# A change to a kernel

A Trainium2 kernel in raw Bass. Each change is traced through the code before it is run; then its result is given, and at the end why.

## The inputs

From the reference program:

~~~python
kernel_name = 'mk_xattn_ffn_d1_seqx_r8_53b102'
~~~

The reference program's inputs, by name, type and shape:

~~~text
x: float32 [32, 64, 512]
ctx_4096: float32 [32, 64, 512]
L0_xattn_Wq: float32 [512, 64]
L0_xattn_Wk: float32 [512, 64]
L0_xattn_Wv: float32 [512, 64]
L0_xattn_Wo: float32 [64, 512]
L0_xattn_bo: float32 [64]
L0_xattn_g: float32 [1, 64, 1]
L0_ffn_gamma: float32 [512]
L0_ffn_beta: float32 [512]
L0_ffn_w1: float32 [512, 512]
L0_ffn_b1: float32 [512]
L0_ffn_w3: float32 [512, 512]
L0_ffn_b3: float32 [512]
~~~

## The kernel

This version passes the check below. Parts that the changes do not touch are left out, as marked.

~~~python
from contextlib import ExitStack
import concourse.bass as bass
from concourse import mybir
F32 = mybir.dt.float32
F32R = mybir.dt.float32r
BF16 = mybir.dt.bfloat16
U32 = mybir.dt.uint32
I32 = mybir.dt.int32
ALU = mybir.AluOpType
ACT = mybir.ActivationFunctionType
AX = mybir.AxisListType.X
P = 128
EPS = 1e-5
QMAX = 127.0
MAGIC = 12582912.0
RSQRT_SEED = float(0x5F3759DF)
CONST_P = ["ident", "ident1", "hsel", "hsel1", "hsel2", "M0", "M0a", "M0b", "M1", "M1a", "M1b", "A0", "A1", "cT0", "cT1",
           "cA0", "cA1", "cA2", "cA3"]
CONST_V = ["r0", "r1", "r2", "r3", "identb", "magic", "neg_magic",
           "q_hi", "q_hi2", "q_lo", "q_sel", "k_hi", "k_hi2", "k_lo0", "k_lo1", "woT", "A_even", "A_odd"]
PREP_V = ["bn", "aggr"]
PREP_A = ["ctx_hi", "qn", "q_hi"]
PREP_P = ["ctx_lo", "q_lo"]
RES_V = ["x1", "bn", "aggr", "x1g"]
RSQRT_V = ["w_norm", "w_res", "w_prep", "shift", "seed"] + [f"{s}{i}" for i in range(3) for s in ("sq", "half", "y")] + ["nmr"]
Z_V = ["zb", "amax", "s", "inv"]
MM1_V = ["u", "ub"]
MM2_V = ["amax", "s", "inv", "f"]
MM1_A = ["quant", "hT"]
MM2_A = ["gelu", "quant", "hT"]
MM_T = ["hT", "mm"]
FW_V = ["amax0", "amax1", "amax2", "amax3", "s", "inv"]
FW_T = ["T0", "T1", "T2", "T3", "scale"]
S3_V = ["rz", "m0", "m1"]
S4_P = [f"{s}{i}" for i in range(2) for s in ("t1_", "t2_", "t3_", "y_")]
def lin(t, a, c):
    if isinstance(t, int) and t == 0:
        return c
    assert c >= 0
    return t * a + c
def of_group(t, g, per, n):
    return lin(t, 2 * per, g * per + n)
def of_batch(t, b, per, n):
    return lin(t, 4 * per, b * per + n)
def of_pair(t, g, per, n):
    return lin(t, per, (g // 2) * per + n)
def wait(eng, sem, value):
    if isinstance(value, int) and value <= 0:
        return
    eng.wait_ge(sem, value)
def held(eng, value):
    return value if isinstance(value, int) else eng.compute_val(value)
def xattn_ffn_kernel(nc, x, ctx, Wq, Wk, Wv, Wo, bo, g, gamma, beta, w1, b1, w3, b3, out):
    NB, C, N = x.shape
    HID = Wq.shape[0]
    H = HID // C
    NG = NB // 2
    NJ = N // P
    NP = HID // P
    FO = w1.shape[0] // P
    assert 2 * C == P and N == 512 and HID == 512 and FO == NJ
    GUARD = 64
    KQ, KK = GUARD + H, GUARD + 1
    S1_BANK = (0, 0, 1, 0, 1, 1, 0, 1)
    MW = P + 2
    with ExitStack() as es:
        def sb(name, shape, dt=F32):
            return es.enter_context(nc.sbuf_tensor(name, shape, dt))
        def ps(name, shape=(P, 512)):
            return es.enter_context(nc.psum_tensor(name, list(shape), F32))
        def sem(name):
            return es.enter_context(nc.semaphore(name))
        xg = x.rearrange("(g b) c n -> g (b c) n", b=2)
        cg = ctx.rearrange("(g b) c n -> g (b c) n", b=2)
        og = out.rearrange("(g b) c n -> g (b c) n", b=2)
        ident, identb = sb("ident", [P, P]), sb("identb", [P, P], BF16)
        hsel = sb("hsel", [P, HID])
        wraw = sb("wraw", [P, 3, NP, C])
        wo_raw = sb("wo_raw", [C, HID])
        woT = sb("woT", [P, NP, C])
        wqS, wkS = sb("wqS", [P, HID], F32R), sb("wkS", [P, HID], F32R)
        wqA = sb("wqA", [KQ, HID], F32R)
        wkA = [sb(f"wkA{i}", [KK, HID], F32R) for i in range(2)]
        Aext = sb("Aext", [KK, H, C + 1])
        boB, g8 = sb("boB", [P, C]), sb("g8", [P, 1])
        gammaB, betaB = sb("gammaB", [P, N]), sb("betaB", [P, N])
        b1B, b3B = sb("b1B", [P, N]), sb("b3B", [P, N])
        magic = sb("magic", [P, 2])
        fw_am, fw_s, fw_inv = (sb(name, [P, 2, FO]) for name in ("fw_am", "fw_s", "fw_inv"))
        wT = [sb(f"wT{i}", [P, NJ, N], BF16) for i in range(2)]
        swB = [sb(f"swB{i}", [P, N]) for i in range(2)]
        xin, cin = [sb(f"xin{i}", [P, N]) for i in range(2)], [sb(f"cin{i}", [P, N]) for i in range(2)]
        qn = sb("qn", [P, N])
        q_hi, q_lo = sb("q_hi", [P, N], F32R), sb("q_lo", [P, N], F32R)
        c_hi, c_lo = sb("c_hi", [P, N], F32R), sb("c_lo", [P, N], F32R)
        qS, cS = [sb(f"qS{i}", [P, N], F32R) for i in range(4)], [sb(f"cS{i}", [P, N], F32R) for i in range(4)]
# ... lines 97 to 100 left out
        FFN_COL, PREP_COL = 8, 9
# ... lines 102 to 108 left out
        V = [sb(f"V{i}", [P, 2, H, C]) for i in range(2)]
        fw_raw = [e[:, :, :] for e in Eq[2:4]]
        t1, t2, t3 = sb("t1", [P, 2, 4, C]), sb("t2", [P, 2, 2, C]), sb("t3", [P, 2, C])
        Y = [sb(f"Y{i}", [P, NJ, 2, C]) for i in range(2)]
# ... lines 113 to 124 left out
        A = [ps(f"A{i}") for i in range(2)]
        B = [ps(f"B{i}") for i in range(2)]
        U = [ps(f"U{i}") for i in range(2)]
        Gb = ps("Gb")
        X = ps("X")
        ld_attn, ld_ffn, ld_w = sem("ld_attn"), sem("ld_ffn"), [sem("ld_w1"), sem("ld_w3")]
        const_pool, const_t, const_v = sem("const_pool"), sem("const_t"), sem("const_v")
        fw_v, fw_q, fw_a, fw_t = sem("fw_v"), sem("fw_q"), sem("fw_a"), sem("fw_t")
        x_in, c_in = [sem(f"x_in{i}") for i in range(2)], [sem(f"c_in{i}") for i in range(2)]
        xr_in = [sem(f"xr_in{i}") for i in range(2)]
        stored = [sem(f"stored{i}") for i in range(2)]
# ... lines 136 to 148 left out
        def group_at(t, gr, steps, name):
            return of_group(t, gr, len(steps), steps.index(name) + 1)
        def batch_at(t, b, steps, name):
            return of_batch(t, b, len(steps), steps.index(name) + 1)
        def rsqrt_at(t, k, name):
            return group_at(t, k + 2, RSQRT_V, name)
        LOOP = 6
        RAMP_IN, RAMP_OUT = range(0, LOOP), range(NG - 2, NG + 5)
        TURNS = (NG - 2 - LOOP) // 2
        def whole(eng, iteration):
            for k in RAMP_IN:
                iteration(0, k)
            with eng.Fori(0, TURNS) as t:
                iteration(t, LOOP)
                iteration(t, LOOP + 1)
            for k in RAMP_OUT:
                iteration(0, k)
        def straight(t):
            return isinstance(t, int)
        def is_group(t, gr):
            return not straight(t) or 0 <= gr < NG
        def is_batch(t, b):
            return not straight(t) or 0 <= b < NB
        def last_group(t, gr):
            return straight(t) and gr == NG - 1
        def own_bank(t, gr):
            return straight(t) and gr >= NG - 3
        def ffn_bank(t, gr, i):
            return A[1 - i] if own_bank(t, gr) else X
        block = es.enter_context(nc.Block())
        @block.sync
        def _(sp):
            def attention_constants():
                for i, w in enumerate((Wq, Wk, Wv)):
                    sp.dma_start(wraw[:, i], w.rearrange("(p q) c -> q p c", q=P)).then_inc(ld_attn, 16)
                sp.dma_start(wo_raw[:, :], Wo).then_inc(ld_attn, 16)
            def ffn_constants():
                sp.dma_start(boB[:, :], bo.rearrange("(a c) -> a c", a=1).broadcast_to((P, C))).then_inc(ld_ffn, 16)
                for h in range(2):
                    sp.dma_start(g8[h * C:(h + 1) * C, :], g[0]).then_inc(ld_ffn, 16)
                for dst, src in ((gammaB, gamma), (betaB, beta), (b1B, b1), (b3B, b3)):
                    sp.dma_start(dst[:, :], src.rearrange("(a n) -> a n", a=1).broadcast_to((P, N))).then_inc(ld_ffn, 16)
            def iteration(t, k):
                if k >= 0 and is_group(t, k + 2):
                    wait(sp, prep_a, group_at(t, k, PREP_A, "q_hi"))
                    sp.dma_start(xin[k % 2][:, :], xg[lin(t, 2, k + 2)]).then_inc(x_in[k % 2], 16)
                if is_group(t, k - 2):
                    wait(sp, res_v, group_at(t, k - 4, RES_V, "x1"))
                    sp.dma_start(xr[k % 2][:, :], xg[lin(t, 2, k - 2)]).then_inc(xr_in[k % 2], 16)
                if is_group(t, k + 1):
                    gr = k + 1
                    moves = (("ctx_lo", c_hi, c_lo, cS, cA, c_moved), ("q_lo", q_hi, q_lo, qS, qA, q_moved))
                    split = {m[0]: held(sp, group_at(t, gr, PREP_P, m[0])) for m in moves}
                    used = [held(sp, of_batch(t, 2 * gr - 4 + h, 8, 8)) for h in range(2)]
                    for step, hi, lo, stack, aux, moved in moves:
                        wait(sp, prep_p, split[step])
                        for h in range(2):
                            wait(sp, s2_logits, used[h])
                            buf, rows = (2 * gr + h) % 4, slice(h * C, (h + 1) * C)
                            for dst, src in ((stack[buf][0:C, :], hi), (stack[buf][C:P, :], lo), (aux[buf][0:C, :], hi)):
                                sp.dma_start(dst.bitcast(F32), src[rows, :].bitcast(F32)).then_inc(moved[gr % 2], 16)
                if is_group(t, k - 5):
                    wait(sp, out_p, of_group(t, k - 5, 1, 1))
                    sp.dma_start(og[lin(t, 2, k - 5)], fo[(k - 5) % 2][:, :]).then_inc(stored[(k - 5) % 2], 16)
                if k >= 0 and is_group(t, k + 2):
                    transposed, split = held(sp, of_group(t, k, 1, 1)), held(sp, group_at(t, k, PREP_P, "ctx_lo"))
                    wait(sp, ctxT_t, transposed)
                    wait(sp, prep_p, split)
                    sp.dma_start(cin[k % 2][:, :], cg[lin(t, 2, k + 2)]).then_inc(c_in[k % 2], 16)
            for gr in range(2):
                sp.dma_start(xin[gr][:, :], xg[gr]).then_inc(x_in[gr], 16)
                sp.dma_start(cin[gr][:, :], cg[gr]).then_inc(c_in[gr], 16)
                if gr == 0:
                    attention_constants()
            for i, w in enumerate((w1, w3)):
                sp.dma_start(fw_raw[i], w.rearrange("(p q) n -> q p n", q=P)).then_inc(ld_w[i], 16)
            iteration(0, -1)
            ffn_constants()
            whole(sp, iteration)
            for s in stored:
                sp.wait_ge(s, 16 + 16 * NG // 2)
        @block.gpsimd
        def _(pool):
            pool.memset(ident[:, :], 0.0).then_inc(const_pool, 1)
            pool.wait_ge(const_pool, 1)
            pool.affine_select(out=ident[:, :], in_=ident[:, :], compare_op=ALU.not_equal, fill=1.0, base=0,
                               pattern=[[-1, P]], channel_multiplier=1).then_inc(const_pool, 1)
            pool.memset(hsel[:, :], 1.0).then_inc(const_pool, 1)
            pool.wait_ge(const_pool, 3)
            pool.affine_select(out=hsel[:, :], in_=hsel[:, :], compare_op=ALU.is_ge, fill=0.0, base=C * GUARD,
                               pattern=[[1, HID]], channel_multiplier=-C).then_inc(const_pool, 1)
            pool.wait_ge(const_pool, 4)
            pool.affine_select(out=hsel[:, :], in_=hsel[:, :], compare_op=ALU.is_ge, fill=0.0, base=C - 1 - C * GUARD,
                               pattern=[[-1, HID]], channel_multiplier=C).then_inc(const_pool, 1)
            def ended(name):
                pool.wait_ge(const_pool, CONST_P.index(name) + 1)
            for i in range(2):
                ended(("hsel2", "M0b")[i])
                pool.memset(Mblk[i][:, :, :], 0.0).then_inc(const_pool, 1)
                ended(f"M{i}")
                pool.memset(Mblk[i][0:C, :, P:P + 1], 1.0).then_inc(const_pool, 1)
# ... lines 250 to 264 left out
            def prep(t, gr):
                pool.wait_ge(prep_a, group_at(t, gr, PREP_A, "ctx_hi"))
                wait(pool, c_moved[(gr - 1) % 2], of_pair(t, gr - 1, 96, 96))
                pool.tensor_tensor(c_lo[:, :], cin[gr % 2][:, :], c_hi[:, :].bitcast(F32), ALU.subtract).then_inc(prep_p, 1)
                pool.wait_ge(prep_a, group_at(t, gr, PREP_A, "q_hi"))
                wait(pool, q_moved[(gr - 1) % 2], of_pair(t, gr - 1, 96, 96))
                pool.tensor_tensor(q_lo[:, :], qn[:, :], q_hi[:, :].bitcast(F32), ALU.subtract).then_inc(prep_p, 1)
            def heads(t, b, hf):
                v, gr = V[hf], b // 2
                def at(name):
                    return batch_at(t, b, S4_P, f"{name}_{hf}")
# ... lines 276 to 286 left out
            def residual(t, gr):
                pool.wait_ge(res_v, group_at(t, gr, RES_V, "x1"))
                wait(pool, out_p, of_group(t, gr - 2, 1, 1))
                pool.tensor_tensor(x1b[gr % 2][:, :], x1[:, :], b3B[:, :], ALU.add).then_inc(x1b_p, 1)
            def normalise(t, gr):
                pool.wait_ge(rsqrt_v, rsqrt_at(t, gr + 2, "y2"))
                wait(pool, yT_t, of_group(t, gr - 1, 1, 1))
                pool.tensor_tensor(yn[:, :, :], Y[gr % 2][:, :, :, :].rearrange("p j b c -> p (j b) c"),
                                   ry[:, 0:8].rearrange("p (a b) -> p a b", b=1).broadcast_to((P, 8, C)),
                                   ALU.mult).then_inc(yn_p, 1)
            def iteration(t, k):
                if straight(t) and k == 1:
                    pool.wait_ge(ld_ffn, 16 * 7)
                if is_group(t, k - 3):
                    normalise(t, k - 3)
                if is_batch(t, 2 * k - 4):
                    heads(t, 2 * k - 4, 1)
                if is_group(t, k + 1):
                    prep(t, k + 1)
                if is_group(t, k - 5):
                    gf = k - 5
                    pool.wait_ge(mm2_v, group_at(t, gf, MM2_V, "f"))
                    wait(pool, stored[gf % 2], of_pair(t, gf, 16, 16))
                    pool.tensor_tensor(fo[gf % 2][:, :], f[:, :], x1b[gf % 2][:, :], ALU.add).then_inc(out_p, 1)
                if is_batch(t, 2 * k - 3):
                    heads(t, 2 * k - 3, 0)
                if is_group(t, k - 3):
                    residual(t, k - 3)
                if is_batch(t, 2 * k - 3):
                    heads(t, 2 * k - 3, 1)
                if is_batch(t, 2 * k - 2):
                    heads(t, 2 * k - 2, 0)
            iteration(0, -2)
            iteration(0, -1)
            whole(pool, iteration)
        @block.scalar
        def _(act):
            def k_row(t, b):
                act.wait_ge(krow_ready, of_batch(t, b, 1, 1))
                wait(act, s2_logits, of_batch(t, b - 2, 8, 4))
                act.activation(wkA[b % 2][GUARD:KK, :], A[0][GUARD:KK, :], ACT.Copy).then_inc(krow_copied, 1)
            def q_rows(t, b):
                act.wait_ge(qrow_ready, of_batch(t, b, 1, 1))
                wait(act, s2_logits, of_batch(t, b - 4, 8, 8))
                act.activation(qA[b % 4][GUARD:KQ, :], A[1][GUARD:KQ, :], ACT.Copy).then_inc(qrow_copied, 1)
            def exp(t, b, n):
                dst = Ek[b % 2][:, n, :] if n < 4 else Eq[b % 4][:, n - 4, :]
                act.wait_ge(s2_logits, of_batch(t, b, 8, n + 1))
                if n == 0:
                    wait(act, gt_ready, of_batch(t, b - 2, 1, 1))
                if n == 4:
                    wait(act, u_ready, of_batch(t, b - 4, 8, 8))
                act.activation(dst, B[n % 2][:, :], ACT.Exp).then_inc(s2_exp, 1)
            def quantise(i, src, done):
                act.activation(qz[:, i, :], src, ACT.Identity, bias=magic[:, 0:1], scale=inv[:, i:i + 1]).then_inc(done, 1)
            def transposed(i, bank, done):
                act.activation(hT[:, i].rearrange("p j r -> p (j r)"), bank[:, :], ACT.Identity,
                               bias=magic[:, 1:2]).then_inc(done, 1)
            def ffn_weight_rows(i, p):
                if p == 0:
                    act.wait_ge(const_v, CONST_V.index("magic") + 1)
                    act.wait_ge(fw_v, (i + 1) * len(FW_V))
                act.activation(fw_raw[i][:, p, :], fw_raw[i][:, p, :], ACT.Identity, bias=magic[:, 0:1],
                               scale=fw_inv[:, i, p:p + 1]).then_inc(fw_q, 1)
            def ffn_weight_part(i, c):
                step = i * len(FW_T) + c + 1
                bank = U[(step - 1) % 2]
                act.wait_ge(fw_t, step)
                if c < NJ:
                    act.activation(wT[i][:, c, :], bank[:, :], ACT.Identity, bias=magic[:, 1:2]).then_inc(fw_a, 1)
                else:
                    act.activation(swB[i][:, :], bank[:, :], ACT.Copy).then_inc(fw_a, 1)
            def quantise_z(t, gr):
                act.wait_ge(z_v, group_at(t, gr, Z_V, "inv"))
                quantise(0, zb[:, :], mm1_a)
            def transposed_z(t, gr):
                act.wait_ge(mm1_t, group_at(t, gr, MM_T, "hT"))
                transposed(0, ffn_bank(t, gr, 0), mm1_a)
            def gelu(t, gr):
                act.wait_ge(mm1_v, group_at(t, gr, MM1_V, "ub"))
                act.activation(h2[:, :], ub[:, :], ACT.Gelu).then_inc(mm2_a, 1)
            def even_slot(t, k, n):
# ... lines 369 to 374 left out
                if n == 1 and is_group(t, gp):
                    act.wait_ge(c_in[gp % 2], of_pair(t, gp, 16, 16))
                    wait(act, c_moved[(gp - 1) % 2], of_pair(t, gp - 1, 96, 96))
                    act.activation(c_hi[:, :], cin[gp % 2][:, :], ACT.Copy).then_inc(prep_a, 1)
                if n == 2 and is_group(t, g2) and not last_group(t, g2):
                    quantise_z(t, g2)
                if n == 3 and is_group(t, gp):
                    act.wait_ge(rsqrt_v, rsqrt_at(t, gp - 2, "nmr"))
                    wait(act, prep_p, group_at(t, gp - 1, PREP_P, "q_lo"))
                    act.activation(qn[:, :], xin[gp % 2][:, :], ACT.Identity, bias=nmr[:, 0:1],
                                   scale=ry[:, PREP_COL:PREP_COL + 1]).then_inc(prep_a, 1)
                if n == 4 and is_group(t, gp):
                    wait(act, q_moved[(gp - 1) % 2], of_pair(t, gp - 1, 96, 96))
                    act.activation(q_hi[:, :], xin[gp % 2][:, :], ACT.Identity, bias=nmr[:, 0:1],
                                   scale=ry[:, PREP_COL:PREP_COL + 1]).then_inc(prep_a, 1)
                if n == 5 and is_group(t, g2) and not last_group(t, g2):
# ... lines 391 to 403 left out
                if n == 3 and is_group(t, g2) and not last_group(t, g2):
                    gelu(t, g2)
                if n == 0 and last_group(t, g2 + 1):
                    quantise_z(t, g2 + 1)
                if n == 2 and last_group(t, g2 + 1):
                    transposed_z(t, g2 + 1)
                if n == 6 and is_group(t, g2):
                    act.wait_ge(mm2_v, group_at(t, g2, MM2_V, "inv"))
                    quantise(1, h2[:, :], mm2_a)
            def iteration(t, k):
                for h, extras in ((0, even_slot), (1, odd_slot)):
                    b1_, b2_, b3_ = (2 * k + h - d for d in range(3))
                    for n in range(8):
                        if n == 5 and is_batch(t, b1_):
                            k_row(t, b1_)
                        if is_batch(t, b2_):
                            exp(t, b2_, n)
                            if n == 0:
                                q_rows(t, b2_)
                        if n == 2 and is_batch(t, b3_):
                            act.wait_ge(gt_ready, of_batch(t, b3_, 1, 1))
                            wait(act, m_ready, of_batch(t, b3_ - 1, 1, 1))
                            act.activation(GTs[:, :], Gb[0:KK, :], ACT.Copy).then_inc(gt_copied, 1)
                        extras(t, k, n)
                        if straight(t) and 2 * k + h in (0, 1) and n >= 4:
                            ffn_weight_rows(h, n - 4)
                        if straight(t) and 2 * k + h in (1, 2) and n >= 3:
                            ffn_weight_part(2 * k + h - 1, n - 3)
            iteration(0, -2)
            iteration(0, -1)
            whole(act, iteration)
        @block.vector
        def _(dve):
            def const(name, ins):
                ins.then_inc(const_v, 1)
            def ffn_weight_max(i, p):
                if p == 0:
                    dve.wait_ge(ld_w[i], 16)
                dve.tensor_reduce(fw_am[:, i, p:p + 1], fw_raw[i][:, p, :], AX, ALU.max,
                                  apply_absolute_value=True).then_inc(fw_v, 1)
            def ffn_weight_scales(i):
                base = i * len(FW_V)
                dve.wait_ge(fw_v, base + FO)
                dve.tensor_scalar(fw_s[:, i, :], fw_am[:, i, :], 1.0 / QMAX, 1e-8, ALU.mult, ALU.max).then_inc(fw_v, 1)
                dve.wait_ge(fw_v, base + FO + 1)
                dve.reciprocal(fw_inv[:, i, :], fw_s[:, i, :]).then_inc(fw_v, 1)
            def constants():
                dve.wait_ge(const_pool, CONST_P.index("hsel2") + 1)
                const("identb", dve.tensor_copy(identb[:, :], ident[:, :]))
                const("magic", dve.memset(magic[:, 0:1], MAGIC))
                const("neg_magic", dve.memset(magic[:, 1:2], -MAGIC))
                for i, (S, lows) in enumerate(((wqS, [wqA]), (wkS, wkA))):
                    dve.wait_ge(const_t, i + 1)
                    const("hi", dve.tensor_copy(S[0:C, :], A[i][0:C, :]))
                    const("hi2", dve.tensor_copy(S[C:P, :], A[i][0:C, :]))
                    dve.wait_ge(const_v, CONST_V.index("q_hi" if i == 0 else "k_hi") + 1)
                    for lo in lows:
                        const("lo", dve.tensor_tensor(lo[0:C, :], A[i][0:C, :], S[0:C, :].bitcast(F32), ALU.subtract))
                    if i == 0:
                        const("q_sel", dve.tensor_copy(wqA[GUARD:KQ, :], hsel[GUARD:KQ, :]))
                dve.wait_ge(const_t, 3)
                const("woT", dve.tensor_copy(woT[:, :, :], B[0][:, 0:NP * C].rearrange("p (q c) -> p q c", q=NP)))
                for p in range(FO):
                    ffn_weight_max(0, p)
                ffn_weight_scales(0)
                dve.wait_ge(const_t, 4)
                dve.wait_ge(const_pool, len(CONST_P))
                for i in range(2):
                    const("A_h", dve.tensor_scalar(Aext[0:C, i::2, 0:C], U[i][0:C, 0:NP * C].rearrange("p (q c) -> p q c", q=NP),
                                                   float(C) ** -0.5, None, ALU.mult))
            def rsqrt(t, k, *names):
                for name in names:
                    if not name.startswith("w_"):
                        dve.wait_ge(rsqrt_v, rsqrt_at(t, k, RSQRT_V[RSQRT_V.index(name) - 1]))
                    if name == "w_norm":
                        if is_group(t, k - 2):
                            dve.wait_ge(norm_v, of_group(t, k - 2, 1, 1))
                        ins = dve.tensor_scalar(rw[:, 0:8], n2[:, :], 1e-24, None, ALU.max)
                    elif name == "w_res":
                        if is_group(t, k - 3):
                            dve.wait_ge(res_v, group_at(t, k - 3, RES_V, "aggr"))
                        ins = dve.tensor_scalar(rw[:, FFN_COL:FFN_COL + 1], fmv[:, 1:2], 1.0 + EPS, EPS * EPS,
                                                ALU.mult, ALU.add)
                    elif name == "w_prep":
                        if is_group(t, k + 2):
                            dve.wait_ge(prep_v, group_at(t, k + 2, PREP_V, "aggr"))
                        ins = dve.tensor_scalar(rw[:, PREP_COL:PREP_COL + 1], pmv[:, 1:2], EPS, None, ALU.add)
                    elif name == "shift":
                        if is_group(t, k + 1):
                            wait(dve, prep_a, group_at(t, k + 1, PREP_A, "q_hi"))
                        if is_group(t, k - 3):
                            dve.wait_ge(yn_p, of_group(t, k - 3, 1, 1))
                        ins = dve.tensor_scalar(ry[:, :].bitcast(U32), rw[:, :].bitcast(U32), 1, None,
                                                ALU.logical_shift_right)
                    elif name == "seed":
                        ins = dve.tensor_scalar(ry[:, :].bitcast(I32), ry[:, :].bitcast(I32), -1.0, RSQRT_SEED,
                                                ALU.mult, ALU.add)
                    elif name.startswith("sq"):
                        ins = dve.tensor_tensor(rt[:, :], ry[:, :], ry[:, :], ALU.mult)
                    elif name.startswith("half"):
                        ins = dve.scalar_tensor_tensor(rt[:, :], rt[:, :], -0.5, rw[:, :], ALU.mult, ALU.mult)
                    elif name.startswith("y"):
                        ins = dve.scalar_tensor_tensor(ry[:, :], rt[:, :], 1.5, ry[:, :], ALU.add, ALU.mult)
                    else:
                        ins = dve.scalar_tensor_tensor(nmr[:, :], pmv[:, 0:1], -1.0, ry[:, PREP_COL:PREP_COL + 1],
                                                       ALU.mult, ALU.mult)
                    ins.then_inc(rsqrt_v, 1)
            def maximum(t, b, n):
                bank = A[S1_BANK[n]]
                dve.wait_ge(s1_logits, of_batch(t, b, 8, n + 1))
                if n < 4:
                    if n == 0:
                        wait(dve, krow_ready, of_batch(t, b - 2, 1, 1))
                    dve.tensor_reduce(nmk[b % 2][:, n:n + 1], bank[:, :], AX, ALU.max, negate=True).then_inc(s1_max, 1)
                else:
                    if n == 4:
                        wait(dve, qrow_ready, of_batch(t, b - 2, 1, 1))
                    dve.tensor_reduce(nmq[b % 2][:, n - 4, :], bank[:, :].rearrange("p (h d) -> p h d", h=H), AX,
                                      ALU.max, negate=True).then_inc(s1_max, 1)
            def m_normalise(t, b):
                dve.wait_ge(m_ready, of_batch(t, b, 1, 1))
                wait(dve, s3_v, batch_at(t, b - 1, S3_V, "m1"))
                m = Gb[:, 0:NP * (C + 1)].rearrange("p (q c) -> p q c", q=NP)
                dve.reciprocal(rz[:, :], m[:, :, C]).then_inc(s3_v, 1)
                dve.wait_ge(s3_v, batch_at(t, b, S3_V, "rz"))
                wait(dve, u_ready, of_batch(t, b - 2, 8, 8))
                for h in range(2):
                    rows = slice(h * C, (h + 1) * C)
                    dve.tensor_tensor(Mblk[b % 2][rows, :, rows], m[rows, :, 0:C],
                                      rz[rows, :].rearrange("p (q a) -> p q a", a=1).broadcast_to((C, NP, C)),
                                      ALU.mult).then_inc(s3_v, 1)
            def sums_inverse(t, b, n):
                uu = U[n % 2][:, 0:2 * MW].rearrange("p (q c) -> p q c", q=2)
                dve.wait_ge(u_ready, of_batch(t, b, 8, n + 1))
                dve.reciprocal(rs[n % 2][:, :, :], uu[:, :, P:MW]).then_inc(u_recip, 1)
            def divide(t, b, n):
                j, pp = n // 2, n % 2
                uu = U[pp][:, 0:2 * MW].rearrange("p (q c) -> p q c", q=2)
                dve.wait_ge(u_recip, of_batch(t, b, 8, n + 1))
                if n % 4 == 0:
                    wait(dve, s4_p, batch_at(t, b - 1, S4_P, f"t1_{j // 2}"))
                dve.tensor_tensor(V[j // 2][:, j % 2, 4 * pp:4 * pp + 4, :].rearrange("p (q h) c -> p q h c", q=2),
                                  uu[:, :, 0:P].rearrange("p q (h c) -> p q h c", h=2),
                                  rs[pp][:, :, :].rearrange("p q (h a) -> p q h a", a=1).broadcast_to((P, 2, 2, C)),
                                  ALU.mult).then_inc(u_used, 1)
            def ffn_row_scale(done, at, i, src, *names):
                for name in names:
# ... lines 551 to 554 left out
                    elif name == "s":
                        dve.wait_ge(done, at("amax"))
                        ins = dve.tensor_scalar(sc[:, i:i + 1], am[:, i:i + 1], 1.0 / QMAX, 1e-8, ALU.mult, ALU.max)
                    else:
                        dve.wait_ge(done, at("s"))
                        ins = dve.reciprocal(inv[:, i:i + 1], sc[:, i:i + 1])
                    ins.then_inc(done, 1)
            def ffn_product(i, bank, dst, done):
                dve.scalar_tensor_tensor(dst, bank[:, :], sc[:, i:i + 1], swB[i][:, :], ALU.mult, ALU.mult).then_inc(done, 1)
            def ffn_z(t, gr):
                dve.wait_ge(rsqrt_v, rsqrt_at(t, gr + 3, "y2"))
                dve.wait_ge(res_v, group_at(t, gr, RES_V, "x1g"))
                wait(dve, mm1_a, group_at(t, gr - 1, MM1_A, "quant"))
                dve.scalar_tensor_tensor(zb[:, :], x1g[:, :], ry[:, FFN_COL:FFN_COL + 1], betaB[:, :], ALU.mult,
                                         ALU.add).then_inc(z_v, 1)
            def ffn_product1(t, gr):
                dve.wait_ge(mm1_t, group_at(t, gr, MM_T, "mm"))
                wait(dve, mm2_a, group_at(t, gr - 1, MM2_A, "quant"))
                ffn_product(0, ffn_bank(t, gr, 0), u[:, :], mm1_v)
            def ffn_bias1(t, gr):
                dve.wait_ge(mm1_v, group_at(t, gr, MM1_V, "u"))
                dve.tensor_tensor(ub[:, :], u[:, :], b1B[:, :], ALU.add).then_inc(mm1_v, 1)
            def even_slot(t, k, n, place):
                g1, g2, g3 = k - 3, k - 4, k - 5
                def at1(name):
                    return group_at(t, g1, RES_V, name)
                def at2(name):
                    return group_at(t, g2, Z_V, name)
# ... lines 583 to 593 left out
                if last_group(t, g1) and (n, place) == (6, 2):
                    rsqrt(t, k, *RSQRT_V)
                if (n, place) == (1, 2) and is_group(t, g3):
                    dve.wait_ge(mm2_t, group_at(t, g3, MM_T, "mm"))
# ... lines 598 to 617 left out
            def odd_slot(t, k, n, place):
                g0, g2, gp = k - 2, k - 4, k + 2
                def at2(name):
                    return group_at(t, g2, MM2_V, name)
                if is_group(t, gp):
                    if (n, place) == (0, 2):
                        dve.wait_ge(x_in[gp % 2], of_pair(t, gp, 16, 16))
                        dve.bn_stats(pst[:, :], xin[gp % 2][:, :]).then_inc(prep_v, 1)
                    if (n, place) == (1, 1):
                        dve.wait_ge(prep_v, group_at(t, gp, PREP_V, "bn"))
# ... lines 628 to 639 left out
                if last_group(t, g2 + 1):
                    if (n, place) == (0, 2):
                        ffn_z(t, g2 + 1)
                        for name in Z_V[1:]:
                            ffn_row_scale(z_v, lambda step: group_at(t, g2 + 1, Z_V, step), 0, zb[:, :], name)
                    if (n, place) == (6, 2):
                        ffn_product1(t, g2 + 1)
                        ffn_bias1(t, g2 + 1)
                if (n, place) == (4, 1) and is_group(t, g0):
                    dve.wait_ge(square_a, of_group(t, g0, 1, 1))
                    dve.tensor_reduce(n2[:, :], sq[:, :, :], AX, ALU.add).then_inc(norm_v, 1)
                if not straight(t) or k == -2 or 0 <= k < NG + 2:
                    rsqrt(t, k, *{(4, 2): ("w_norm", "w_res", "w_prep"), (5, 0): ("shift",), (5, 1): ("seed",), (5, 2): ("sq0",),
                                  (6, 0): ("half0",), (6, 1): ("y0",), (6, 2): ("sq1",), (7, 0): ("half1",), (7, 1): ("y1",),
                                  (7, 2): ("sq2", "half2", "y2", "nmr")}.get((n, place), ()))
            def iteration(t, k):
                for h, extras in ((0, even_slot), (1, odd_slot)):
                    b1_, b3_, b4_ = (2 * k + h - d for d in (0, 2, 3))
                    for n in range(8):
                        late = n in (1, 5, 6)
                        if not late and is_batch(t, b1_):
                            maximum(t, b1_, n)
                        if n == 4 and is_batch(t, b3_):
                            m_normalise(t, b3_)
                        extras(t, k, n, 0)
                        if is_batch(t, b4_):
                            sums_inverse(t, b4_, n)
                        extras(t, k, n, 1)
                        if is_batch(t, b4_):
                            divide(t, b4_, n)
                        if late and is_batch(t, b1_):
                            maximum(t, b1_, n)
                        extras(t, k, n, 2)
                        if straight(t) and k == 0 and h == 0:
                            if n < 4:
                                rsqrt(t, -1, *RSQRT_V[4 * n:4 * n + 4])
                            else:
                                ffn_weight_max(1, n - 4)
                        if straight(t) and k == 0 and h == 1 and n == 0:
                            ffn_weight_scales(1)
                if straight(t) and k == 0:
                    dve.wait_ge(ld_ffn, 16 * 7)
                    dve.tensor_scalar(g8[:, :], g8[:, :], float(C) ** 0.5, None, ALU.mult).then_inc(const_v, 1)
                    dve.wait_ge(const_v, len(CONST_V) + 1)
            for i, cols in enumerate((rw, pmv, fmv, n2)):
                const(f"r{i}", dve.memset(cols[:, :], 1.0))
            dve.wait_ge(const_v, 4)
            iteration(0, -2)
            constants()
            iteration(0, -1)
            whole(dve, iteration)
        @block.tensor
        def _(pe):
            pe.wait_ge(ld_attn, 16 * 4)
            pe.wait_ge(const_pool, 2)
            for i in range(2):
                for p in range(NP):
                    last = pe.transpose(A[i][0:C, p * P:(p + 1) * P], wraw[:, i, p, :], ident[:, :])
                last.then_inc(const_t, 1)
            for p in range(NP):
                last = pe.transpose(B[0][:, p * C:(p + 1) * C], wo_raw[:, p * P:(p + 1) * P], ident[0:C, 0:C])
            last.then_inc(const_t, 1)
            pe.wait_ge(const_v, CONST_V.index("woT") + 1)
            for h in range(2):
                rows = slice(h * C, (h + 1) * C)
                for p in range(NP):
                    last = pe.matmul(U[h][0:C, p * C:(p + 1) * C], wraw[rows, 2, p, :], woT[rows, p, :],
                                     start=True, stop=True)
            last.then_inc(const_t, 1)
            pe.wait_ge(const_v, CONST_V.index("k_lo1") + 1)
            pe.wait_ge(const_pool, len(CONST_P))
            def guard_logits(t, b, n):
                s, cols, gr = b % 4, slice(n % 4 * P, (n % 4 + 1) * P), b // 2
                if n == 0:
                    wait(pe, s1_max, of_batch(t, b - 1, 8, 7))
                elif n == 2:
                    wait(pe, qrow_copied, of_batch(t, b - 1, 1, 1))
                elif n == 6:
                    pe.wait_ge(krow_copied, of_batch(t, b, 1, 1))
                else:
                    pe.wait_ge(s1_max, of_batch(t, b, 8, {1: 1, 3: 2, 4: 3, 5: 5, 7: 6}[n]))
                if b % 2 == 0 and n % 4 == 0:
                    moved = (c_moved, q_moved)[n // 4]
                    pe.wait_ge(moved[gr % 2], of_pair(t, gr, 96, 96))
                lhsT, rhs = (wkS[:, cols], cS[s][:, :]) if n < 4 else (qS[s][:, cols], wqS[:, :])
                pe.matmul(A[S1_BANK[n]][:, :], lhsT, rhs, start=True, stop=True).then_inc(s1_logits, 1)
            def k_row(t, b):
                pe.wait_ge(s1_max, of_batch(t, b, 8, 4))
                for p in range(NP):
                    last = pe.matmul(A[0][GUARD:KK, p * P:(p + 1) * P], nmk[b % 2][:, p:p + 1], identb[:, :],
                                     start=True, stop=True)
                last.then_inc(krow_ready, 1)
            def q_rows(t, b):
                pe.wait_ge(s1_max, of_batch(t, b, 8, 8))
                for j in range(NJ):
                    last = pe.matmul(A[1][GUARD:KQ, j * P:(j + 1) * P], nmq[b % 2][:, j, :], identb[:, :],
                                     start=True, stop=True)
                last.then_inc(qrow_ready, 1)
            def logits(t, b, n):
                s, cols = b % 4, slice(n % 4 * P, (n % 4 + 1) * P)
# ... lines 740 to 743 left out
                if n < 4:
                    pe.matmul(bank, cS[s][:, cols], wkS[:, :], start=True, stop=False)
                    last = pe.matmul(bank, cA[s][:, cols], wkA[b % 2][:, :], start=False, stop=True)
                else:
                    pe.matmul(bank, wqS[:, cols], qS[s][:, :], start=True, stop=False)
                    last = pe.matmul(bank, wqA[:, cols], qA[s][:, :], start=False, stop=True)
                last.then_inc(s2_logits, 1)
            def kv(t, b, j):
                gr = b // 2
                if j == 0:
                    wait(pe, s3_v, batch_at(t, b - 1, S3_V, "m1"))
                    pe.wait_ge(ctxT_a, of_group(t, gr, 1, 1))
                pe.wait_ge(s2_exp, of_batch(t, b, 8, j + 1))
                last = pe.matmul(Gb[0:KK, :], cT[gr % 2][:, j, b % 2, :], Ek[b % 2][:, j, :], start=j == 0, stop=j == NJ - 1)
                if j == NJ - 1:
                    last.then_inc(gt_ready, 1)
            def m_rows(t, b):
                pe.wait_ge(gt_copied, of_batch(t, b, 1, 1))
                for h in range(H):
                    lo, col = h % 2 * C, h // 2 * (C + 1)
                    last = pe.matmul(Gb[lo:lo + C, col:col + C + 1], GTs[:, h * C:(h + 1) * C], Aext[:, h, :],
                                     start=True, stop=True)
                last.then_inc(m_ready, 1)
            def attend(t, b, n):
                j, pp = n // 2, n % 2
                if n == 0:
                    if straight(t) and b == 0:
                        pe.wait_ge(fw_a, 2 * len(FW_T))
                    pe.wait_ge(s3_v, batch_at(t, b, S3_V, "m1"))
                    pe.wait_ge(s2_exp, of_batch(t, b, 8, 8))
                wait(pe, u_used, of_batch(t, b, 8, n - 1))
                for q in range(2):
                    last = pe.matmul(U[pp][:, q * MW:(q + 1) * MW], Eq[b % 4][:, 2 * pp + q, j * P:(j + 1) * P],
                                     Mblk[b % 2][:, 2 * pp + q, :], start=True, stop=True)
                last.then_inc(u_ready, 1)
            def ffn_transpose(i, bank, done):
                for c in range(NJ):
                    last = pe.transpose(bank[:, c * P:(c + 1) * P], qz[:, i, c * P:(c + 1) * P], ident[:, :])
                last.then_inc(done, 1)
            def ffn_matmul(i, bank, done):
                for c in range(NJ):
                    last = pe.matmul(bank[:, :], hT[:, i, c, :], wT[i][:, c, :], start=c == 0, stop=c == NJ - 1)
                last.then_inc(done, 1)
            def ffn_weight_part(i, c):
                step = i * len(FW_T) + c
                bank = U[step % 2]
                if step == 0:
                    pe.wait_ge(const_v, len(CONST_V))
                wait(pe, fw_a, step - 1)
                if c < NJ:
                    pe.wait_ge(fw_q, (i + 1) * FO)
                    for p in range(FO):
                        last = pe.transpose(bank[:, p * P:(p + 1) * P], fw_raw[i][:, p, c * P:(c + 1) * P], ident[:, :])
                else:
                    for p in range(FO):
                        last = pe.matmul(bank[:, p * P:(p + 1) * P], fw_s[:, i, p:p + 1].broadcast_to((P, P)), ident[:, :],
                                         start=True, stop=True)
                last.then_inc(fw_t, 1)
            def even_slot(t, k, n):
                g1, g2, g3 = k - 3, k - 4, k - 5
# ... lines 804 to 806 left out
                if n == 2 and is_group(t, g1):
                    if own_bank(t, g3):
                        pe.wait_ge(res_v, group_at(t, g1 - 1, RES_V, "x1"))
                    elif is_group(t, g3):
                        pe.wait_ge(mm2_v, group_at(t, g3, MM2_V, "f"))
                    else:
                        pe.wait_ge(ctxT_a, of_group(t, k - 1, 1, 1))
                    pe.wait_ge(yn_p, of_group(t, g1, 1, 1))
                    for j in range(NJ):
                        last = pe.transpose(X[:, j * P:(j + 1) * P], yn[:, 2 * j:2 * j + 2, :].rearrange("p b c -> p (b c)"),
                                            ident[:, :])
                    last.then_inc(yT_t, 1)
                if n == 4 and is_group(t, g2) and not last_group(t, g2):
                    if own_bank(t, g2 - 1):
# ... lines 821 to 828 left out
            def odd_slot(t, k, n):
                g2 = k - 4
                if n == 0 and is_group(t, k):
                    pe.wait_ge(c_in[k % 2], of_pair(t, k, 16, 16))
                    if is_group(t, k - 4):
                        pe.wait_ge(mm1_v, group_at(t, k - 4, MM1_V, "u"))
                    elif k == 3:
                        pe.wait_ge(res_v, group_at(t, k - 3, RES_V, "x1"))
                    else:
                        wait(pe, ctxT_a, of_group(t, k - 1, 1, 1))
                    for j in range(NJ):
                        last = pe.transpose(X[:, j * P:(j + 1) * P], cin[k % 2][:, j * P:(j + 1) * P], ident[:, :])
                    last.then_inc(ctxT_t, 1)
                if last_group(t, g2 + 1):
                    if n == 1:
# ... lines 844 to 849 left out
                if n == 7 and is_group(t, g2):
# ... lines 851 to 857 left out
                    ffn_transpose(1, ffn_bank(t, g2, 1), mm2_t)
            def iteration(t, k):
                for h, extras in ((0, even_slot), (1, odd_slot)):
                    b1_, b2_, b3_, b4_ = (2 * k + h - d for d in range(4))
                    for n in range(8):
                        late = n in (1, 5, 6)
                        if not late and is_batch(t, b1_):
                            guard_logits(t, b1_, n)
                        if n == 4 and is_batch(t, b3_):
                            m_rows(t, b3_)
                        if is_batch(t, b4_):
                            attend(t, b4_, n)
                        if is_batch(t, b2_):
                            logits(t, b2_, n)
                        if late and is_batch(t, b1_):
                            guard_logits(t, b1_, n)
                        if n == 0 and is_batch(t, b2_):
                            q_rows(t, b2_)
                        if n == 4 and is_batch(t, b1_):
                            k_row(t, b1_)
                        if n in (0, 2) and is_batch(t, b3_):
                            kv(t, b3_, 2 + n // 2)
                        if n in (5, 7) and is_batch(t, b2_):
                            kv(t, b2_, n // 2 - 2)
                        extras(t, k, n)
                        if straight(t) and 2 * k + h in (1, 2) and 2 <= n < 2 + len(FW_T):
                            ffn_weight_part(2 * k + h - 1, n - 2)
            iteration(0, -2)
            iteration(0, -1)
            whole(pe, iteration)
_INS = ["x", "ctx_4096", "L0_xattn_Wq", "L0_xattn_Wk", "L0_xattn_Wv", "L0_xattn_Wo", "L0_xattn_bo", "L0_xattn_g",
        "L0_ffn_gamma", "L0_ffn_beta", "L0_ffn_w1", "L0_ffn_b1", "L0_ffn_w3", "L0_ffn_b3"]
def kernel(**inputs):
# ... lines 891 to 895 left out
    for name in _INS:
        a = _np.ascontiguousarray(inputs[name])
        arrays[f"in_{name}"] = a
        args.append(nc.dram_tensor(f"in_{name}", a.shape, mybir.dt.from_np(a.dtype), kind="ExternalInput").ap())
    shape = arrays["in_x"].shape
    args.append(nc.dram_tensor("out_0", shape, F32, kind="ExternalOutput").ap())
# ... lines 902 to 905 left out
~~~

## The check

Each version is built for the chip and then run in the instruction-level simulator with its race detector on. The run must end, and the outputs must be finite and agree with the reference within bounds. A version can fail by a data race, a semaphore race, a deadlock, NaN or inf, wrong values, a read of memory that it has not written, or a refusal by the build. The simulator fills memory that was never written with NaN and refuses most reads of bytes that still belong to an earlier tile. The race detector takes semaphore waits and drains, with what follows from them, as order. Queue order serves between TensorE's matmuls and transposes, except in the row-tile case below; on another engine it does not order a compute instruction's write after an earlier compute instruction's read, whatever the distance. It also counts as data races, when nothing orders them, two engines on one PSUM bank and 32-partition quadrant, reads included; two matmuls from different row tiles of one tiling mode into one bank and quadrant; and two Pool instructions in which different Q7 cores both read or both write the same 16 partitions, the cores being counted from each operand's start partition. A wait on an engine's compute instruction covers its earlier compute instructions. Most reads of SBUF or PSUM bytes last written under another tensor's name are refused, padding included.

## Change 1, to the kernel above

~~~diff
--- before.py
+++ after.py
@@ -17,7 +17,7 @@
 CONST_P = ["ident", "ident1", "hsel", "hsel1", "hsel2", "M0", "M0a", "M0b", "M1", "M1a", "M1b", "A0", "A1", "cT0", "cT1",
            "cA0", "cA1", "cA2", "cA3"]
 CONST_V = ["r0", "r1", "r2", "r3", "identb", "magic", "neg_magic",
-           "q_hi", "q_hi2", "q_lo", "q_sel", "k_hi", "k_hi2", "k_lo0", "k_lo1", "woT", "A_even", "A_odd"]
+           "k_hi", "k_hi2", "k_lo0", "k_lo1", "q_hi", "q_hi2", "q_lo", "q_sel", "woT", "A_even", "A_odd"]
 PREP_V = ["bn", "aggr"]
 PREP_A = ["ctx_hi", "qn", "q_hi"]
 PREP_P = ["ctx_lo", "q_lo"]
@@ -188,6 +188,9 @@
                     sp.dma_start(g8[h * C:(h + 1) * C, :], g[0]).then_inc(ld_ffn, 16)
                 for dst, src in ((gammaB, gamma), (betaB, beta), (b1B, b1), (b3B, b3)):
                     sp.dma_start(dst[:, :], src.rearrange("(a n) -> a n", a=1).broadcast_to((P, N))).then_inc(ld_ffn, 16)
+            def first_loads(gr):
+                sp.dma_start(xin[gr][:, :], xg[gr]).then_inc(x_in[gr], 16)
+                sp.dma_start(cin[gr][:, :], cg[gr]).then_inc(c_in[gr], 16)
             def iteration(t, k):
                 if k >= 0 and is_group(t, k + 2):
                     wait(sp, prep_a, group_at(t, k, PREP_A, "q_hi"))
@@ -207,6 +210,8 @@
                             buf, rows = (2 * gr + h) % 4, slice(h * C, (h + 1) * C)
                             for dst, src in ((stack[buf][0:C, :], hi), (stack[buf][C:P, :], lo), (aux[buf][0:C, :], hi)):
                                 sp.dma_start(dst.bitcast(F32), src[rows, :].bitcast(F32)).then_inc(moved[gr % 2], 16)
+                        if k == -1 and step == "ctx_lo":
+                            first_loads(1)
                 if is_group(t, k - 5):
                     wait(sp, out_p, of_group(t, k - 5, 1, 1))
                     sp.dma_start(og[lin(t, 2, k - 5)], fo[(k - 5) % 2][:, :]).then_inc(stored[(k - 5) % 2], 16)
@@ -215,14 +220,11 @@
                     wait(sp, ctxT_t, transposed)
                     wait(sp, prep_p, split)
                     sp.dma_start(cin[k % 2][:, :], cg[lin(t, 2, k + 2)]).then_inc(c_in[k % 2], 16)
-            for gr in range(2):
-                sp.dma_start(xin[gr][:, :], xg[gr]).then_inc(x_in[gr], 16)
-                sp.dma_start(cin[gr][:, :], cg[gr]).then_inc(c_in[gr], 16)
-                if gr == 0:
-                    attention_constants()
+            first_loads(0)
+            attention_constants()
+            iteration(0, -1)
             for i, w in enumerate((w1, w3)):
                 sp.dma_start(fw_raw[i], w.rearrange("(p q) n -> q p n", q=P)).then_inc(ld_w[i], 16)
-            iteration(0, -1)
             ffn_constants()
             whole(sp, iteration)
             for s in stored:
@@ -425,8 +427,9 @@
                             wait(act, m_ready, of_batch(t, b3_ - 1, 1, 1))
                             act.activation(GTs[:, :], Gb[0:KK, :], ACT.Copy).then_inc(gt_copied, 1)
                         extras(t, k, n)
-                        if straight(t) and 2 * k + h in (0, 1) and n >= 4:
-                            ffn_weight_rows(h, n - 4)
+                        if straight(t) and 2 * k + h == 1:
+                            for p in ((0, 1), (2, 3))[n] if n < 2 else (n - 4,) if n >= 4 else ():
+                                ffn_weight_rows(n // 4, p)
                         if straight(t) and 2 * k + h in (1, 2) and n >= 3:
                             ffn_weight_part(2 * k + h - 1, n - 3)
             iteration(0, -2)
@@ -452,20 +455,17 @@
                 const("identb", dve.tensor_copy(identb[:, :], ident[:, :]))
                 const("magic", dve.memset(magic[:, 0:1], MAGIC))
                 const("neg_magic", dve.memset(magic[:, 1:2], -MAGIC))
-                for i, (S, lows) in enumerate(((wqS, [wqA]), (wkS, wkA))):
+                for i, (S, lows) in enumerate(((wkS, wkA), (wqS, [wqA]))):
                     dve.wait_ge(const_t, i + 1)
                     const("hi", dve.tensor_copy(S[0:C, :], A[i][0:C, :]))
                     const("hi2", dve.tensor_copy(S[C:P, :], A[i][0:C, :]))
-                    dve.wait_ge(const_v, CONST_V.index("q_hi" if i == 0 else "k_hi") + 1)
+                    dve.wait_ge(const_v, CONST_V.index("k_hi" if i == 0 else "q_hi") + 1)
                     for lo in lows:
                         const("lo", dve.tensor_tensor(lo[0:C, :], A[i][0:C, :], S[0:C, :].bitcast(F32), ALU.subtract))
-                    if i == 0:
+                    if i == 1:
                         const("q_sel", dve.tensor_copy(wqA[GUARD:KQ, :], hsel[GUARD:KQ, :]))
                 dve.wait_ge(const_t, 3)
                 const("woT", dve.tensor_copy(woT[:, :, :], B[0][:, 0:NP * C].rearrange("p (q c) -> p q c", q=NP)))
-                for p in range(FO):
-                    ffn_weight_max(0, p)
-                ffn_weight_scales(0)
                 dve.wait_ge(const_t, 4)
                 dve.wait_ge(const_pool, len(CONST_P))
                 for i in range(2):
@@ -670,13 +670,12 @@
                         if late and is_batch(t, b1_):
                             maximum(t, b1_, n)
                         extras(t, k, n, 2)
-                        if straight(t) and k == 0 and h == 0:
-                            if n < 4:
-                                rsqrt(t, -1, *RSQRT_V[4 * n:4 * n + 4])
-                            else:
-                                ffn_weight_max(1, n - 4)
-                        if straight(t) and k == 0 and h == 1 and n == 0:
-                            ffn_weight_scales(1)
+                        if straight(t) and k == 0 and h == 0 and n < 4:
+                            rsqrt(t, -1, *RSQRT_V[4 * n:4 * n + 4])
+                        if straight(t) and k == 0 and n // 4 != h:
+                            ffn_weight_max(h, n % 4)
+                        if straight(t) and k == 0 and n == (7, 3)[h]:
+                            ffn_weight_scales(h)
                 if straight(t) and k == 0:
                     dve.wait_ge(ld_ffn, 16 * 7)
                     dve.tensor_scalar(g8[:, :], g8[:, :], float(C) ** 0.5, None, ALU.mult).then_inc(const_v, 1)
@@ -694,7 +693,7 @@
             pe.wait_ge(const_pool, 2)
             for i in range(2):
                 for p in range(NP):
-                    last = pe.transpose(A[i][0:C, p * P:(p + 1) * P], wraw[:, i, p, :], ident[:, :])
+                    last = pe.transpose(A[i][0:C, p * P:(p + 1) * P], wraw[:, 1 - i, p, :], ident[:, :])
                 last.then_inc(const_t, 1)
             for p in range(NP):
                 last = pe.transpose(B[0][:, p * C:(p + 1) * C], wo_raw[:, p * P:(p + 1) * P], ident[0:C, 0:C])
@@ -706,7 +705,7 @@
                     last = pe.matmul(U[h][0:C, p * C:(p + 1) * C], wraw[rows, 2, p, :], woT[rows, p, :],
                                      start=True, stop=True)
             last.then_inc(const_t, 1)
-            pe.wait_ge(const_v, CONST_V.index("k_lo1") + 1)
+            pe.wait_ge(const_v, CONST_V.index("q_sel") + 1)
             pe.wait_ge(const_pool, len(CONST_P))
             def guard_logits(t, b, n):
                 s, cols, gr = b % 4, slice(n % 4 * P, (n % 4 + 1) * P), b // 2
~~~

### Trace

**Step 1. Hunks in order.**
- `CONST_V`: the four `k_*` names move ahead of the four `q_*` names. Indices count `const_v`.
- SP: `first_loads(gr)` is defined (xin, cin, x_in, c_in).
- SP `iteration`: at `k == -1`, after the "ctx_lo" moves, `first_loads(1)` is issued.
- SP prologue: group 0 loads, attention constants, `iteration(0, -1)`, then w1/w3 into `fw_raw` (ld_w).
- Scalar: `ffn_weight_rows` for both weights now sits in slot 2k+h == 1 (fw_raw, fw_q).
- Vector `constants`: k is unpacked from A[0], q from A[1]; the maxima and scales of weight 0 leave.
- Vector `iteration`: both weights' maxima and scales run in k == 0 (fw_am, fw_s, fw_inv, fw_v).
- Tensor: `wraw[:, 1 - i]` goes into A[i]; the wait name becomes "q_sel".

**Step 2. const_v counts.** Vector emits r0..r3 (1 to 4), identb 5, magic 6, neg_magic 7. Loop i=0 has S=wkS: hi 8, hi2 9, then a wait on `CONST_V.index("k_hi") + 1` = 8, lo 10, lo 11. Loop i=1 has S=wqS: hi 12, hi2 13, a wait on index("q_hi")+1 = 12, lo 14, `if i == 1` q_sel 15. Then woT 16, A_even 17, A_odd 18. The list gives k_hi 7, k_lo1 10, q_hi 11, q_sel 14, woT 15. Each "lo" reads `S[0:C, :]`, written by "hi", and the waits at 8 and 12 cover exactly that. Counts and names agree.

**Step 3. Do the swapped banks hold the right weights?** wraw is filled in the order (Wq, Wk, Wv). For i=0 the tensor engine transposes `wraw[:, 1, p, :]`, Wk, into A[0], and const_t becomes 1; for i=1, Wq into A[1], const_t 2. Vector waits `const_t, i + 1` and copies A[0] into wkS and both wkA, A[1] into wqS and wqA. All of wraw is behind `ld_attn` 64. The values are right.

**Step 4. Can a guard logit overwrite A before vector has read it?** The tensor engine waits const_v for woT (16), then for q_sel (15), before `guard_logits`. The last vector reads of A[0] and A[1] are counts 11 and 14. The 16 covers both, as well as the B[0] read for woT and the q_sel write of wqA. The old name k_lo1 would now be only 11, but the new wait names the last one. Ordered.

**Step 5. Does SP at k == -1 close a cycle?** `iteration(0, -1)` has gr = 0. `used` is of_batch(0, -4+h, 8, 8), at most -16, so `wait` returns. It waits prep_p for ctx_lo of group 0 = 1. Pool's `prep(0, 0)` runs in its own iteration -1 and needs ctx_hi of group 0 on scalar, which needs `c_in[0]` 16, loaded first. Then group 1 is loaded. The q_lo moves need prep_p 2, hence scalar's q_hi, hence nmr of group 0, `rsqrt_at(t, -2, "nmr")`, which vector produces in its iteration -2 from xin[0]. None of this needs group 1 or the FFN weights.

Scalar's line fixing gp is left out. If gp is k+1, group 0 is split at k = -1. If it is k+2, group 0 is split at k = -2, and group 1's ctx_hi needs only c_in[1] and c_moved[0], both posted without further scalar work. Neither reading blocks.

**Step 6. Who needs group 1?** Vector's odd slot at k = -1 has gp = 1: `x_in[1]` >= of_pair(0,1,16,16) = 16. This now arrives after ctx_lo of group 0. That result depended on neither vector's constants nor its iteration -1, so vector merely stalls. Each of x_in[1] and c_in[1] still receives one first increment of 16; the next DMA to those buffers is at SP k = 1, behind q_hi and the ctxT_t wait. Inside the Fori k is 6 or 7, so the extra load is issued once. The 96 increments of moved[0] keep their number.

**Step 7. Vector k == 0 loops.** `n // 4 != h`: for h=0, n = 4..7 gives ffn_weight_max(0, 0..3); for h=1, n = 0..3 gives ffn_weight_max(1, 0..3). Scales are at h=0 n=7 and h=1 n=3, each after its own fourth maximum. fw_v: 1-4, s 5, inv 6; 7-10, s 11, inv 12. `base + FO` = 4 and 10, then 5 and 11. Same order as the counters expect. p == 0 waits ld_w[i] 16. Those loads follow SP's iteration -1, which by step 5 needs nothing of vector k = 0. The four rsqrt slices at h=0 n<4 are unchanged and cover all 15 names.

**Step 8. Scalar slot 1.** n=0: weight 0 rows 0, 1; n=1: rows 2, 3; n=2, 3: none; n=4..7: `n // 4` = 1, rows 0..3. fw_q counts 4 then 8, as `(i + 1) * FO` expects. At n=0 the wait is fw_v 6, from vector h=0 n=7; at n=4 it is fw_v 12, from vector h=1 n=3.

Does it deadlock? Vector h=0 n=7 needs s1_logits 8 of batch 0, which needs krow_copied 1, given by scalar at h=0 n=5. Scalar no longer stops in slot 0 on weights. Vector h=1 n=3 needs s1_logits 12, from tensor h=1 n=3. Tensor reaches that after its n=2 `ffn_weight_part(0, 0)`, which waits fw_q 4 = scalar's n=1; scalar there needs exp(0,1), s2_logits 2, issued by tensor at n=1. At tensor n=2, `guard_logits(1, 2)` wants qrow_copied 1, given by scalar at n=0 before its rows. Tensor n=4 is step 2 and waits fw_a 1, scalar's n=3 part, before scalar's n=4 wait on fw_v 12. No loop among the printed waits. The left-out `logits` lines and slot lines are not altered.

**Step 9. Races over fw_raw, which is Eq[2:4].** DMA writes, vector reads behind ld_w, scalar rewrites in place behind fw_v 6 or 12, which cover all maxima of that weight and, transitively, the DMA. Tensor reads behind fw_q. The first exp into Eq[2] is batch 2, n=4, at slot 3; it waits s2_logits 21, a tensor instruction issued after the transposes of slots 1 and 2, and a wait covers the engine's earlier instructions. Eq[3] comes one slot later.

**Step 10. Remaining reads.** `magic[:, 1:2]` is used by scalar's first part; its explicit const_v wait is 6 while neg_magic is 7. The fw_v 6 wait covers it, since vector wrote neg_magic earlier. fw_s read by the tensor "scale" matmul is ordered by fw_q through scalar's fw_v wait. U for weight parts waits const_v 18 at step 0. Vector's A_h reads of U still follow const_t 4. Every operand is an unchanged form.

**Step 11. Weighing.** No fault was found. The riskiest new access is scalar's in-place rewrite of fw_raw[0], right after vector's late maxima; `act.wait_ge(fw_v, (i + 1) * len(FW_V))` closes it. The riskiest new wait is SP's group 1 load behind ctx_lo, whose chain rests on group 0 only. The forecast is that the version passes.

Verdict before the run: it passes the check (chance of passing: 93 in 100).

### Result

The version passed the check.

## Why change 1 passed

A near version deadlocked:

~~~text
DeadlockException: Deadlock detected!
simulate(): machine quiescent with 41 timeline(s) still parked — deadlock:
  core 0 I-105: parked on SemWait { wait: SyncWait { sync_type: semaphore, id: 125, ant_name: Some("prep_p"), wait_mode: sem_ge_imm, wait_value: Some(5), wait_reg: None }, receive_overhead_ns: 0 }
  core 0 I-1093: parked on SemWait { wait: SyncWait { sync_type: semaphore, id: 134, ant_name: Some("s2_logits"), wait_mode: sem_ge_imm, wait_value: Some(4), wait_reg: None }, receive_overhead_ns: 8 }
[cut]
~~~

From that version to this one:

~~~diff
--- before.py
+++ after.py
@@ -429,5 +429,6 @@
                         extras(t, k, n)
                         if straight(t) and 2 * k + h == 1:
-                            ffn_weight_rows(n // 4, n % 4)
+                            for p in ((0, 1), (2, 3))[n] if n < 2 else (n - 4,) if n >= 4 else ():
+                                ffn_weight_rows(n // 4, p)
                         if straight(t) and 2 * k + h in (1, 2) and n >= 3:
                             ffn_weight_part(2 * k + h - 1, n - 3)
~~~

The easiest place to break was the hand-over of weight 0 in slot 1 (`2 * k + h == 1`). The tensor engine's `ffn_weight_part(0, 0)` sits at the end of n=2 and waits fw_q 4, that is all four scalar rows. Its `logits` for n=3, which raise s2_logits to 4, come only afterwards.

The rule is from the code: each engine takes its waits in program order, so the fourth row must be issued before the scalar engine's `exp` of n=3.

`for p in ((0, 1), (2, 3))[n] if n < 2 ...` puts rows 2 and 3 at n=1, where the scalar engine has needed only s2_logits 2. The tensor engine reaches fw_q 4 and goes on.

In the near version `ffn_weight_rows(n // 4, n % 4)` put row 3 at n=3, behind `exp(0, 3)`, which waits s2_logits 4. That increment stood behind the tensor wait for fw_q 4, and row 3 stood behind the exp: a cycle. The message's I-1093, parked on s2_logits 4, is very likely that exp. I-105, on prep_p 5, fits SP's wait for ctx_lo of group 2 (2·2+1) and is likely a consequence. The tensor wait is not in the printed part.

Weight 1 has slack: its rows end at n=7 of slot 1, and its first transpose is at n=2 of slot 2.

On a chip. No chip run of this version is shown, and a pass in the simulator leaves that open.

The trace in hindsight. The forecast was right. Step 8 decided it: it placed rows 2 and 3 at n=1, tied that to s2_logits 2, and set it against the tensor engine's fw_q 4 wait at n=2, the exact pair that locked in the near version. Recounted: const_v 8, 12, 15 and 16, fw_v 6 and 12, fw_q 4 and 8, s2_logits 21 all hold. 

Step 5 rested on a left-out line for gp and step 8 on left-out `logits` and slot lines. The pass settles that neither hides a deadlock in the run. Step 11 ranked the fw_raw rewrite and SP's load as riskiest and did not single out the n=1 row placement.

To carry over. When work is moved between slots of engines that wait on each other, compare the last producer's slot with the consumer's, and check which wait the producer's engine must pass first and whether that increment stands behind the consumer's own wait.
